# A change to a kernel

A Trainium2 kernel in raw Bass. Each change is traced through the code before it is run; then its result is given, and at the end why.

## The inputs

From the reference program:

~~~python
kernel_name = 'mk_decoder_postln_d2_seqx_r4_7ba172'
~~~

The reference program's inputs, by name, type and shape:

~~~text
x: float32 [8, 256, 256]
ctx_1024: float32 [8, 256, 256]
mask_BxS2_if1: int32 [8, 256]
L0_attn_wq: float32 [256, 256]
L0_attn_wk: float32 [256, 256]
L0_attn_wv: float32 [256, 256]
L0_attn_wg: float32 [256, 256]
L0_attn_wo: float32 [256, 256]
L0_attn_ln_w: float32 [256]
L0_attn_ln_b: float32 [256]
L0_xattn_Wq: float32 [256, 256]
L0_xattn_Wk: float32 [256, 256]
L0_xattn_Wv: float32 [256, 256]
L0_xattn_Wo: float32 [256, 256]
L0_ffn_norm_w: float32 [256]
L0_ffn_router_w: float32 [256, 8]
L0_ffn_w1: float32 [8, 256, 512]
L0_ffn_w3: float32 [8, 256, 512]
L0_ffn_w2: float32 [8, 512, 256]
L1_attn_WQ: float32 [256, 256]
L1_attn_WK: float32 [256, 256]
L1_attn_WV: float32 [256, 256]
L1_attn_WO: float32 [256, 256]
L1_xattn_Wq: float32 [256, 256]
L1_xattn_bq: float32 [256]
L1_xattn_Wk: float32 [256, 256]
L1_xattn_bk: float32 [256]
L1_xattn_Wv: float32 [256, 256]
L1_xattn_bv: float32 [256]
L1_xattn_Wp: float32 [256, 256]
L1_xattn_bp: float32 [256]
L1_ffn_gate_w: float32 [8, 256]
L1_ffn_gate_b: float32 [8]
L1_ffn_w1: float32 [8, 256, 256]
L1_ffn_b1: float32 [8, 256]
L1_ffn_w3: float32 [8, 256, 256]
L1_ffn_b3: float32 [8, 256]
L1_ffn_w2: float32 [8, 256, 256]
L1_ffn_b2: float32 [8, 256]
L1_ffn_ws1: float32 [512, 256]
L1_ffn_bs1: float32 [512]
L1_ffn_ws3: float32 [512, 256]
L1_ffn_bs3: float32 [512]
L1_ffn_ws2: float32 [256, 512]
L1_ffn_bs2: float32 [256]
~~~

## The kernel

This version passes the check below. Parts that the changes do not touch are left out, as marked.

~~~python
from contextlib import ExitStack
import numpy as np
import concourse.bass as bass
from concourse import mybir
F32 = mybir.dt.float32
BF16 = mybir.dt.bfloat16
F16 = mybir.dt.float16
I32 = mybir.dt.int32
ALU = mybir.AluOpType
ACT = mybir.ActivationFunctionType
AX = mybir.AxisListType
P = 128
NB = 8
S = 256
D = 256
H = 16
HD = D // H
KC = D // P
TPB = S // P
NT = NB * TPB
# ... lines 21 to 75 left out
    def __init__(self, eng, sem, base=0, per=0, i=0):
        self.eng, self.sem, self.base, self.per, self.i, self.n = eng, sem, base, per, i, 0
# ... lines 78 to 134 left out
        self.eng, self.sem, self.n = eng, sem, base
# ... lines 136 to 140 left out
STRIPS = 4
ROWS = P // STRIPS
PASSES = 3
def rows_of(r):
    return slice(ROWS * r, ROWS * (r + 1))
# ... lines 146 to 416 left out
def attention_block_0(nc, g, dram):
# ... lines 418 to 425 left out
    with nc.Block(no_gpsimd_drain=True) as block:
        @block.sync
        def _(sp):
            for b in range(NB):
                sp.dma_start(X[:, TPB * b:TPB * (b + 1), :], dram["x"][b].rearrange("(t p) d -> p t d", p=P)).then_inc(g.x_loaded[b], 16)
            for b in range(NB):
                if b >= CTX:
                    R.wait_full(sp, ("xV", b - CTX))
                sp.dma_start(g.CT[b % CTX][:], dram["ctxT"][b]).then_inc(g.context_loaded[b % CTX], 16)
            for c in range(KC):
                R.wait_full(sp, ("sO", NB - 2, c))
            for e in AHEAD:
                sp.dma_start(g.EXPERTS[:, e * 2 * EXPERT // 3:(e + 1) * 2 * EXPERT // 3], dram["wa_0"][e]).then_inc(g.w_loaded, 16)
        @block.gpsimd
        def _(pool):
            pool.dma_start(g.MASKK[:], dram["maskT"]).then_inc(g.mask_loaded, 16)
# ... lines 442 to 445 left out
            pool.dma_start(g.MASKI[:], dram["mask"].partition_broadcast(P)).then_inc(g.mask_loaded, 16)
# ... lines 447 to 499 left out
        def _(act):
            for name, t in (("wq5", g.WF), ("ident", g.IDENT), ("identb", g.IDENTB), ("deck", g.DECK), ("decq", g.DECQ), ("pair", g.PAIR), ("hiddenb", g.HIDB),
                            ("two", g.TWO), ("lnwb", g.LNWB)):
                act.dma_start(t[:], dram[name].partition_broadcast(P) if name == "lnwb" else dram[name]).then_inc(g.loaded[name], 16)
                if name == "wq5":
                    for n in "kv":
                        act.dma_start(g.W[n][:], dram["a0" + n]).then_inc(g.context_w_loaded, 16)
            for n in "qo":
                act.dma_start(g.W[n][:], dram["a0" + n]).then_inc(g.attn_w_loaded, 16)
# ... lines 509 to 588 left out
        def _(dve):
# ... lines 590 to 640 left out
            def quantised_input(b):
                level(dve, chain, g.XN[:], g.INV[:], g.XS[:])
# ... lines 643 to 910 left out
                    project_features(("K", b0), KREF)
                if b2 is not None:
                    project_tokens(("rP", b2), ("rZ", b2), OREF, g.ZQT)
                if b1 is not None:
                    retention_values(b1, 0)
                if b3 is not None:
                    shifts(pe, g, b3)
                if b4 is not None:
                    softmax_values(pe, g, b4, 0)
                if b1 is not None:
                    retention_values(b1, 1)
                if b3 is not None:
                    weight_scores(pe, g, b3, 2)
    g.attended = NB
    g.stats["out"].used = NB
    g.rp_base = g.xb_base = g.km_base = 0
    g.ctx_base = 0
def settle(eng, g):
    eng.sem_inc(g.settled, 1)
E = 8
TILES = 2 * NT + E - 1
XSLOTS = 4
PEELED = 3
SCATTER_LAG = 6
BT = 4
BLOCKS = NT // BT
AHEAD_BLOCKS = 3
QUARTERS = 4
QT = NT // QUARTERS
def moe_layer(nc, g, dram, out, layer):
    with ExitStack() as scope:
        def ab(name, shape, dt=F32):
            return scope.enter_context(nc.sbuf_tensor(f"{name}_{layer}", shape, dt))
        FH = (512, 256)[layer]
        g.FH, g.FC = FH, FH // P
        if layer == 0:
            room = Room(g.EXPERTS)
# ... lines 948 to 954 stand in the diff
            g.GATE = [ab(f"GATE{n}", [P, NT]) for n in range(2)]
        token_statistics(g, ab)
        g.IDX, g.SIDX, g.EXP = ab("IDX", [P, TILES], I32), ab("SIDX", [P, TILES], I32), ab("EXP", [P, TILES], I32)
        if layer == 0:
            g.X0, g.NORMW, g.SQ = ab("X0", [P, NT, D]), ab("NORMW", [P, KC]), ab("SQ", [P, NT])
        else:
            g.BCOL = ab("BCOL", [P, E, 2 * FH // P])
        for turn in range(2 - layer):
            with ExitStack() as buffers:
                route_buffers(nc, g, buffers, layer, turn)
                route_tokens(nc, g, dram, layer, turn)
            with ExitStack() as buffers:
                tile_buffers(nc, g, buffers, layer)
                expert_tiles(nc, g, dram, out, layer, turn)
            g.moe += 1
def token_statistics(g, ab):
    g.TST, g.TMV, g.TVE, g.TRSTD = ab("TST", [P, NT, 6]), ab("TMV", [P, NT, 2]), ab("TVE", [P, NT]), ab("TRSTD", [P, NT])
def route_buffers(nc, g, scope, layer, turn):
    def ab(name, shape, dt=F32):
        return scope.enter_context(nc.sbuf_tensor(f"{name}_{g.moe}", shape, dt))
    g.ZNT = g.ZNT_1 if layer else g.NORMED_T
    if turn:
        room = ab("ROOM", [P, 4 * QT * D])
        g.SQUARES = room[:].rearrange("p (t d) -> p t d", t=NT)
        g.places = quarter_places(room[:]) + quarter_places(g.NORMED.rearrange("p t d -> p (t d)"))
    g.TMAX, g.LOGIT, g.SCORE = ab("TMAX", [P, NT]), ab("LOGIT", [P, NT, E]), ab("SCORE", [P, NT, E])
    g.RANK, g.LEFT, g.TOP = ab("RANK", [P, NT, E]), ab("LEFT", [P, NT, E]), ab("TOP", [P, NT])
    g.CHOSEN, g.BOTH = ab("CHOSEN", [P, 2, NT, E]), ab("BOTH", [P, NT, E], BF16)
    g.PAIRS, g.SUMS = ab("PAIRS", [P, 2, NT, E]), ab("SUMS", [P, 2, NT])
    g.TOTAL, g.TILE, g.UPTO, g.CUM, g.BASE = ab("TOTAL", [P, E]), ab("TILE", [P, E]), ab("UPTO", [P, E, E]), ab("CUM", [P, E]), ab("BASE", [P, E])
    g.PLACE, g.PF, g.PJ = ab("PLACE", [P, NT, E]), ab("PF", [P, 2, NT]), ab("PJ", [P, 2, NT])
    g.PJH, g.PSH = ab("PJH", [P, 2, NT], F16), ab("PSH", [P, 2, NT], F16)
    g.ROW1, g.ROWS1, g.NONE = ab("ROW1", [P, TILES]), ab("ROWS1", [P, TILES]), ab("NONE", [P, TILES])
    g.OJ = ab("OJ", [P, 2, TILES, NT], F16)
    g.OS = room[:, 0:P * NT].bitcast(F16).rearrange("p (n s t) -> p n s t", n=2, t=NT) if turn else ab("OS", [P, 2, P, NT], F16)
    g.LE, g.ENDED = ab("LE", [P, TILES, E]), ab("ENDED", [P, TILES])
    g.LGT = ab("LGT", [P, BT * P])
    if layer == 0:
        g.ZN = g.NORMED
# ... lines 994 to 1000 stand in the diff
        g.CWS, g.CWT = ab("CWS", [P, NT, 3, ROWS], BF16), ab("CWT", [3 * ROWS, NT * P], BF16)
def quarter_places(room):
    room = room.rearrange("p (k n t d) -> p k n t d", k=2, n=2, t=QT)
    return [room[:, k, :, :, :] for k in range(2)]
def tile_buffers(nc, g, scope, layer):
    def ab(name, shape, dt=F32):
        return scope.enter_context(nc.sbuf_tensor(f"{name}_{g.moe}", shape, dt))
    g.YS = ab("YS", [P, XSLOTS, D])
    g.ROWS_T, g.SLT, g.HH = ab("ROWS_T", [P, 2, KC, P]), ab("SLT", [P, 2, g.FC, P]), ab("HH", [P, 2, g.FC, P])
    place = ab("PLACE_G", [P, 4 * QT * D])
    g.BT, g.WCUR = ab("BT", [P, 2, 2 * g.FC]), place[:, 0:2 * KC * 2 * g.FH].rearrange("p (k c n) -> p k c n", k=2, c=KC)
    if layer == 1:
        g.places = quarter_places(place[:]) + quarter_places(ab("PLACE_H", [P, 4 * QT * D])[:])
ROUTE_CONST = E * E + E + P + 2 * TILES + NT
def route_constants():
    rows = [np.tril(np.ones((E, E))).reshape(-1), E - np.arange(E), np.arange(P), np.arange(TILES), NT * P + 1 + np.arange(TILES) % 2]
    same = np.tile(np.concatenate(rows), (P, 1))
    token = np.arange(NT)[None, :] * P + np.arange(P)[:, None] + 1
    return np.concatenate([same, token], axis=1).astype(np.float32)
PLACE_STEPS = 8, 3
def route_tokens(nc, g, dram, layer, turn):
    R, X = g.ring, g.X
    k = g.moe + 1
    first_load = layer == 1 or turn == 0
    gathered = layer == 0 and turn == 1
    FC = 4
    left = range(AHEAD_BLOCKS if layer == 1 else 0, BLOCKS)
    names = [("lg",)] if layer == 1 else []
    for b in left:
        names += [("zT", b, c) for c in range(KC)]
        if b == 1 and layer == 0:
            names += [("lg",)]
    names += [("lt",)]
    if layer == 1:
        for n in range(BLOCKS):
            for f in range(FC):
                names += [("h1", n, f), ("h3", n, f)]
# ... lines 1038 to 1058 left out
    def logits(pe, blocks):
        for c in range(KC):
            for b in blocks:
# ... lines 1062 to 1066 left out
                last = pe.matmul(R.bank(("lg",))[rows_of(b), :], g.RWN[:, c, :], g.ZNT[:, c, BT * P * b:BT * P * (b + 1)], start=(c == 0), stop=(c == KC - 1))
# ... lines 1068 to 1109 left out
    def pieces_of_bias(dve, step):
        dve.wait_ge(g.pieces_loaded, 16)
        step(dve.memset(g.CWS[:], 0.0))
        for j in range(3):
            own = slice(ROWS * j, ROWS * (j + 1))
# ... lines 1115 to 1193 left out
    def shared_vector(dve, step, places):
# ... lines 1195 to 1200 left out
        for n in range(BLOCKS):
            for f in range(FC):
# ... lines 1203 to 1206 left out
                for _ in range(PLACE_STEPS[0] if n == 0 and f == FC - 1 else PLACE_STEPS[1] if n else 0):
                    next(places, None)
            if n == BLOCKS - 1:
                for _ in places:
# ... lines 1211 to 1225 left out
    def shared_tensor(pe):
        def output(n):
            R.wait_all_drained(pe, [("h3", n, f) for f in range(FC)])
            for p in range(BT // 2):
                R.wait_free(pe, ("o", n, p))
                for t in range(2):
                    for f in range(FC):
                        pe.matmul(R.bank(("o", n, p))[:, D * t:D * (t + 1)], g.HT[n % 2][:, f, (2 * p + t) * P:(2 * p + t + 1) * P],
                                  g.W2[:, D * f:D * (f + 1)], start=(f == 0), stop=False)
                    at = (BT * n + 2 * p + t) * P
                    last = pe.matmul(R.bank(("o", n, p))[:, D * t:D * (t + 1)], g.CWT[:, at:at + P], g.B2S[:], start=False, stop=True)
                R.filled(last, ("o", n, p))
        pe.wait_ge(g.shared_loaded, 48)
        pe.wait_ge(g.bias_loaded, 32)
        for n in range(BLOCKS):
            for f in range(FC):
                for which, wt in (("h1", g.W1), ("h3", g.W3)):
                    R.wait_free(pe, (which, n, f))
                    for c in range(KC):
                        at = (c * FC + f) * P
                        last = pe.matmul(R.bank((which, n, f)), wt[:, at:at + P], g.ZNT[:, c, BT * P * n:BT * P * (n + 1)], start=(c == 0), stop=(c == KC - 1))
                    R.filled(last, (which, n, f))
            if n == 0:
                count(pe)
                pe.wait_ge(g.gates_ready, 1)
                for b in range(BLOCKS):
                    R.wait_free(pe, ("gT", b))
                    for t in range(BT):
                        last = pe.matmul(R.bank(("gT", b))[0:3 * ROWS, P * t:P * (t + 1)], g.CWS[:, BT * b + t, :, :].rearrange("p j k -> p (j k)"), g.IDENTB[:], start=True, stop=True)
                    R.filled(last, ("gT", b))
            if n == 1:
                R.wait_all_drained(pe, [("gT", b) for b in range(BLOCKS)])
            if n == BLOCKS - 1:
                lists(pe)
            if n:
                output(n - 1)
        output(BLOCKS - 1)
    with nc.Block(no_gpsimd_drain=True) as block:
# ... lines 1264 to 1270 stand in the diff
                sp.dma_start(g.TRIB[:], dram["earlier"]).then_inc(g.router_loaded, 16)
                if layer == 0:
                    sp.dma_start(g.NORMW[:], dram["normw"]).then_inc(g.router_loaded, 16)
# ... lines 1274 to 1281 stand in the diff
                    sp.dma_start(g.WA[:, e, :, :].rearrange("p c n -> p (c n)"), dram[f"wa_{layer}"][e]).then_inc(g.w_loaded, 16)
                sp.dma_start(g.WB[:, e, :, :].rearrange("p c n -> p (c n)"), dram[f"wb_{layer}"][e]).then_inc(g.w_loaded, 16)
            if layer == 1:
                for b in range(BLOCKS):
                    store_rows(sp, X, b)
            if first_load:
                for e in range(E):
                    load(e)
            if turn:
                token_loads(sp, g, 0)
            sp.wait_ge(g.rows_stored, k * BLOCKS * 16)
        @block.gpsimd
        def _(pool):
            if layer == 0:
                for b in range(BLOCKS):
                    tiles = slice(BT * b, BT * (b + 1))
# ... lines 1298 to 1304 stand in the diff
            pool.wait_ge(g.idx_ready, k)
            pool.wait_ge(g.rows_stored, k * BLOCKS * 16)
            for j in range(XSLOTS):
                gather_rows(pool, g, j)
        @block.scalar
        def _(act):
            for b in left:
                if turn:
                    act.wait_ge(g.g_used, b + 1)
                if layer == 0:
                    for t in range(BT * b, BT * (b + 1)):
                        last = act.activation(g.SQUARES[:, t, :], X[:, t, :], ACT.Square, scale=D ** -0.5, accum_out=g.SQ[:, t:t + 1])
                    last.then_inc(g.squares_summed, 1)
                for c in range(KC):
                    if layer or turn or c == 0:
                        copy_transposed(act, b, c)
            R.wait_full(act, ("lg",))
            R.drained(act.activation(g.LGT[:], R.bank(("lg",)), ACT.Copy), ("lg",))
            if layer == 0:
                for b in range(BLOCKS):
                    act.wait_ge(g.rms_ready, (k - 1) * BLOCKS + b + 1)
                    for t in range(BT * b, BT * (b + 1)):
                        last = act.activation(g.ZN[:, t, :], X[:, t, :], ACT.Copy, scale=g.TRSTD[:, t:t + 1])
                    last.then_inc(g.zn_ready, 1)
                    act.wait_ge(g.zn_ready, (k - 1) * BLOCKS + b + 1)
                    store_rows(act, g.ZN, b)
            act.wait_ge(g.logits_ready, k)
            act.activation(g.SCORE[:], g.LOGIT[:], ACT.Exp).then_inc(g.scores_exp, 1)
            if layer == 1:
                act.wait_ge(g.bias_loaded, 32)
                for n in range(BLOCKS):
                    for f in range(FC):
                        at = n * FC + f
                        R.wait_full(act, ("h1", n, f))
                        R.drained(act.activation(g.SL[:, at % RING, :], R.bank(("h1", n, f)), ACT.Silu, bias=g.BIAS[:, 0, f:f + 1]), ("h1", n, f))
                    if n == 0:
                        for b in range(BLOCKS):
                            R.wait_full(act, ("gT", b))
                            R.drained(act.activation(g.CWT[:, BT * P * b:BT * P * (b + 1)], R.bank(("gT", b))[0:3 * ROWS, :], ACT.Copy), ("gT", b))
        @block.vector
        def _(dve):
            step = Steps(dve, g.dve_step, g.dve_base)
            if k == 1:
                step(dve.memset(g.TPOW[:], -0.5))
            def mean_squares(b):
                tiles = slice(BT * b, BT * (b + 1))
# ... lines 1351 to 1357 stand in the diff
                    dve.tensor_copy(g.RWN[:, :, 0:E], g.RW[:]).then_inc(g.rwn_ready, 1)
            if first_load:
                step(dve.memset(g.RWN[:], 0.0))
            if layer == 1:
                router_weights()
                pieces_of_bias(dve, step)
            if layer == 0 and turn == 0:
                for b in range(BLOCKS):
                    copy_transposed(dve, b, 1)
                    mean_squares(b)
                    if b == 1:
                        router_weights()
            elif layer == 0:
                for b in range(BLOCKS):
                    token_sums(dve, g, step, 0, b)
# ... lines 1373 to 1379 stand in the diff
            logit = g.LOGIT[:].rearrange("p (b t) e -> p b t e", b=BLOCKS)
            if layer == 0:
                dve.wait_ge(g.rms_ready, k * BLOCKS)
                R.drained(dve.tensor_tensor(logit, scores, g.TRSTD[:].rearrange("p (b t) -> p b t", b=BLOCKS).unsqueeze(3).broadcast_to(by_block), ALU.mult), ("lt",))
            else:
                R.drained(dve.tensor_tensor(logit, scores, g.ROW[:].unsqueeze(1).unsqueeze(1).broadcast_to(by_block), ALU.add), ("lt",))
            R.wait_drained(dve, ("lt",))
            step(dve.tensor_reduce(g.TMAX[:], g.LOGIT[:], AX.X, ALU.max))
            dve.tensor_tensor(g.LOGIT[:], g.LOGIT[:], spread(g.TMAX[:]), ALU.subtract).then_inc(g.logits_ready, 1)
            dve.wait_ge(g.logits_ready, k)
            top_two(dve, step)
            if layer == 1:
                chosen_sums(dve, step)
                gates(dve, step)
                step(dve.tensor_tensor(g.SCORE[:], g.SCORE[:], spread(g.TMAX[:]), ALU.mult))
                dve.wait_ge(g.chosen_ready, k)
                step(dve.memset(g.CW[:], 1.0))
                step(dve.tensor_tensor(g.CW[:, :, 0:E], g.SCORE[:], g.BOTH[:], ALU.mult))
                pieces_of_gates(dve, step)
            places = place_pairs(dve, step)
            if layer == 1:
                shared_vector(dve, step, places)
            for _ in places:
                pass
            if layer == 0:
                make_lists(dve, step)
                chosen_sums(dve, step)
                gates(dve, step)
            g.dve_base += step.n
        @block.tensor
        def _(pe):
            for b in left:
                if turn:
                    pe.wait_ge(g.g_used, b + 1)
                for c in range(KC):
                    R.wait_free(pe, ("zT", b, c))
                    for t in range(BT):
                        last = pe.transpose(R.bank(("zT", b, c))[:, P * t:P * (t + 1)], X[:, BT * b + t, P * c:P * (c + 1)], g.IDENT[:])
# ... lines 1418 to 1428 left out
def gather_rows(pool, g, j):
    pool.indirect_dma_start(g.XS[:, j % XSLOTS, :], None, g.rows_dram, bass.IndirectOffsetOnAxis(ap=g.IDX[:, j:j + 1], axis=0)).then_inc(g.xs_loaded[j % XSLOTS], 16)
PIECES = ((0, 2), (2, 4), (4, 8), (8, 12), (12, 16))
def token_loads(sp, g, r):
    sp.wait_ge(g.y_free, XSLOTS + (r + 1) * TILES)
    for k, (first, end) in enumerate(PIECES):
        q, t = divmod(first, QT)
        for n in range(2):
            at = (NT * n + first) * P
            sp.dma_start(g.places[q][:, n, t:t + end - first, :], g.y_dram[at:at + (end - first) * P, :].rearrange("(t p) d -> p t d", p=P)).then_inc(g.g_loaded[k], 16)
def token_sums(dve, g, step, r, q):
    X = g.X
    for k, (first, end) in enumerate(PIECES):
        if first // QT == q:
            dve.wait_ge(g.g_loaded[k], (r + 1) * 32)
            for t in range(first, end):
                last = dve.scalar_tensor_tensor(X[:, t, :], g.places[q][:, 0, t - QT * q, :], g.GATE[0][:, t:t + 1], X[:, t, :], ALU.mult, ALU.add)
            step(last)
            for t in range(first, end):
                last = dve.scalar_tensor_tensor(X[:, t, :], g.places[q][:, 1, t - QT * q, :], g.GATE[1][:, t:t + 1], X[:, t, :], ALU.mult, ALU.add)
    last.then_inc(g.g_used, 1)
def quarter_statistics(dve, g, step, r, q):
    X, own, tiles = g.X, range(QT * q, QT * (q + 1)), slice(QT * q, QT * (q + 1))
# ... lines 1452 to 1460 left out
def quarter_root(pool, g, layer, q):
    tiles = slice(QT * q, QT * (q + 1))
    pool.wait_ge(g.fvar_ready, layer * QUARTERS + q + 1)
    pool.tensor_tensor(g.TRSTD[:, tiles], g.TVE[:, tiles], g.TPOW[:, tiles], ALU.pow).then_inc(g.frstd_ready, 1)
def quarter_normalised(dve, g, layer, q):
    X = g.X
    dve.wait_ge(g.frstd_ready, layer * QUARTERS + q + 1)
    for t in range(QT * q, QT * (q + 1)):
        ins = dve.tensor_scalar(X[:, t, :], X[:, t, :], g.TMV[:, t, 0:1], g.TRSTD[:, t:t + 1], ALU.subtract, ALU.mult)
        if t % 2:
            ins.then_inc(g.final_ready, 1)
def expert_tiles(nc, g, dram, out, layer, turn):
# ... lines 1473 to 1477 left out
    assert LOOPED % XSLOTS == 0 and XSLOTS % 2 == 0 and PEELED >= 2
    def turns(slot):
        return (TILES - slot + XSLOTS - 1) // XSLOTS
    def each_tile(eng, body, extra):
        for c in range(PEELED):
            body(0, c)
        with eng.Fori(0, LOOPED // XSLOTS) as i:
            for v in range(XSLOTS):
# ... lines 1486 to 1490 left out
    def tile(i, c):
        return i * XSLOTS + c
    def slot_use(i, c, slot):
        return i + (c // XSLOTS + r * turns(slot))
    with nc.Block(no_gpsimd_drain=True) as block:
        @block.gpsimd
        def _(pool):
            def residual(q):
                tiles = slice(QT * q, QT * (q + 1))
# ... lines 1500 to 1503 left out
            def gather(j):
                pool.wait_ge(g.t_full, base + j - XSLOTS + 1)
# ... lines 1506 to 1508 left out
            def scatter(j):
# ... lines 1510 to 1512 left out
                pool.indirect_dma_start(g.y_dram, bass.IndirectOffsetOnAxis(ap=g.SIDX[:, j:j + 1], axis=0), g.YS[:, j % XSLOTS, :], None).then_inc(g.y_stored[j % XSLOTS], 16)
            def landed(j):
                pool.wait_ge(g.y_stored[j % XSLOTS], (slot_use(0, j, j % XSLOTS) + 1) * 16)
                pool.sem_inc(g.y_free, 1)
            for j in range(TILES + SCATTER_LAG):
                if XSLOTS <= j < TILES:
# ... lines 1519 to 1529 left out
        def _(sp):
            if layer == 0 and turn == 1:
                sp.wait_ge(g.t_full, base + 2 * XSLOTS)
                for n in "kvqo":
                    sp.dma_start(g.W[n][:], dram["a1" + n]).then_inc(g.one_loaded, 16)
                for name, t in (("rowmask", g.RM), ("block", g.BLK)):
                    sp.dma_start(t[:], dram[name]).then_inc(g.one_loaded, 16)
                sp.dma_start(g.LB[:], dram["linb"].partition_broadcast(P)).then_inc(g.one_loaded, 16)
                for n in "qkvp":
                    sp.dma_start(g.LW[n][:], dram["l" + n]).then_inc(g.one_loaded, 16)
            if layer == 1:
                token_loads(sp, g, r)
                for j in range(NT // 2):
                    sp.wait_ge(g.final_ready, NT // 2 + j + 1)
                    sp.dma_start(out.rearrange("b (t p) d -> p (b t) d", p=P)[:, 2 * j:2 * j + 2, :], X[:, 2 * j:2 * j + 2, :]).then_inc(g.stored, 16)
                sp.wait_ge(g.stored, 16 * (NT // 2))
        @block.scalar
        def _(act):
# ... lines 1548 to 1568 left out
            def results(i, c):
                slot = c % XSLOTS
# ... lines 1571 to 1580 left out
            if r == 0:
                act.sem_inc(g.y_free, XSLOTS)
            each_tile(act, body, 2)
        @block.vector
        def _(dve):
            def weights(i, c):
# ... lines 1587 to 1606 left out
            def body(i, c):
                if there(i, c):
                    weights(i, c)
# ... lines 1610 to 1622 left out
        def _(pe):
            def expert(i, c):
                return pe.value_load(g.EXP[0:1, bass.ds(tile(i, c), 1)], min_val=0, max_val=E - 1)
            def weights(w, e, c, n0, n1):
                return w[:, bass.ds(e, 1), c, n0:n1].rearrange("p a n -> p (a n)")
            def rows(i, c):
                slot = c % XSLOTS
# ... lines 1630 to 1632 left out
                for n in range(KC):
                    last = pe.transpose(T[c % 2][:, P * n:P * (n + 1)], g.XS[:, slot, P * n:P * (n + 1)], g.IDENT[:])
# ... lines 1635 to 1646 left out
            def outputs(i, c, e):
# ... lines 1648 to 1651 left out
                for f in range(FC):
                    last = pe.matmul(O[c % 2][:, 0:D], g.HH[:, c % 2, f, :], weights(g.WB, e, f, 0, D), start=(f == 0), stop=(f == FC - 1))
# ... lines 1654 to 1710 left out
        if b2 is not None:
            names += [("sO", b2, 0), ("sO", b2, 1)]
        if b3 is not None:
            names += [("lQ", b3)]
    names += [("zT", AHEAD_BLOCKS - 1, c) for c in range(KC)]
    return names
def transposed_ahead(pe, g, b):
    R = g.banks
    pe.wait_ge(g.normed, BT // TPB * (b + 1))
    for c in range(KC):
        R.wait_free(pe, ("zT", b, c))
        for t in range(BT):
            last = pe.transpose(R.bank(("zT", b, c))[:, P * t:P * (t + 1)], g.X[:, BT * b + t, P * c:P * (c + 1)], g.IDENT[:])
        R.filled(last, ("zT", b, c))
def copied_ahead(act, g, b):
    R = g.banks
    for c in range(KC):
        R.wait_full(act, ("zT", b, c))
        R.drained(act.activation(g.ZNT_1[:, c, BT * P * b:BT * P * (b + 1)], R.bank(("zT", b, c)), ACT.Copy), ("zT", b, c))
def attention_block_1(nc, g, dram):
    R, X = g.banks, g.X
    R.plan(tenants_1(), 1)
    g.hidden = lambda b: g.HIDB[:]
    g.queries = lambda b: g.QS[b % 2]
    g.keys = lambda b: g.KS[b % 2]
    g.values = lambda b: g.VS[b % 2]
    g.padded = False
    KV = P + HPC
    GROUPS = TPB * H
    def tiles(b):
        return X[:, TPB * b:TPB * (b + 1), :]
    with nc.Block(no_gpsimd_drain=True) as block:
        @block.sync
        def _(sp):
            token_loads(sp, g, 1)
            for b in range(NB):
                if b >= SLOTS:
# ... lines 1748 to 1753 stand in the diff
            def residual(b):
                pool.wait_ge(g.x1_ready, b + 1)
                pool.tensor_tensor(g.XP[b % 2][:], g.XB[b % 2][:], g.LB[:, 3:4, :].broadcast_to([P, TPB, D]), ALU.add).then_inc(g.xp_ready, 1)
            for q in range(2):
                quarter_root(pool, g, 0, q)
            for turn in range(NB + 4):
                b0, b1, b2, b3, b4 = stages(turn, 5)
                if b1 is not None:
                    later_weights(pool, g, b1, 2, 0)
                    later_weights(pool, g, b1, 1, 0)
                    later_weights(pool, g, b1, 0, 1)
                if b3 is not None:
                    residual(b3)
                if b1 is not None:
                    later_weights(pool, g, b1, 1, 1)
                if b4 is not None:
                    inverse_root(pool, g, "two", b4)
                if turn in (1, 2):
                    quarter_root(pool, g, 0, turn + 1)
                if b0 is not None:
                    later_weights(pool, g, b0, 2, 1)
                if b1 is not None:
                    inverse_root(pool, g, "one", b1)
                if b0 is not None:
                    later_weights(pool, g, b0, 0, 0)
        @block.scalar
        def _(act):
            act.wait_ge(g.v_cleared, 1)
            def exponent(b, t, shifted, done):
                act.wait_ge(shifted, b + 1)
                act.activation(t[:], t[:], ACT.Exp).then_inc(done, 1)
            for turn in range(NB + 5):
                b0, b1, b2, b3, b4, b5 = stages(turn, 6)
                if b1 is not None:
                    copy_bank(act, g, ("K", b1), g.KS[b1 % 2][:])
                    copy_values(act, g, ("V", b1), g.VS[b1 % 2])
                if b0 is not None:
# ... lines 1791 to 1823 left out
        def _(dve):
# ... lines 1825 to 1891 left out
            def linear_out(b):
# ... lines 1893 to 1896 left out
                if b:
                    dve.wait_ge(g.normed, b)
                R.drained(dve.tensor_tensor(g.YP[:], R.bank(name).rearrange("p (t d) -> p t d", t=TPB), g.XP[b % 2][:], ALU.add), name)
                R.wait_drained(dve, name)
            def linear_norm(b):
                centred(dve, g, "two", b, g.YP, tiles(b)).then_inc(g.normed, 1)
# ... lines 1903 to 1963 left out
        def _(pe):
# ... lines 1965 to 2014 left out
            for turn in range(NB + 5):
# ... lines 2016 to 2018 left out
                if b0 is not None:
                    pe.wait_ge(g.final_ready, b0 + 1)
# ... lines 2021 to 2077 left out
def build(nc, dram, out):
    with ExitStack() as ctx:
        g = Buffers()
        def sb(name, shape, dt=F32):
            return ctx.enter_context(nc.sbuf_tensor(name, shape, dt))
        def sem(name):
            return ctx.enter_context(nc.semaphore(name))
        def slots(name, shape, dt=F32):
            return [sb(f"{name}{s}", shape, dt) for s in range(SLOTS)]
        psum = ctx.enter_context(nc.psum_tensor("psum", [P, 8, 512], F32))
# ... lines 2088 to 2092 left out
        g.shift_ready, g.gates_made, g.cleared, g.vr_cleared, g.pad_ready, g.mid_ready = (sem(n) for n in ("shift_ready", "gates_made", "cleared", "vr_cleared", "pad_ready", "mid_ready"))
        g.context_loaded, g.context_w_loaded = [sem(f"context_loaded{k}") for k in range(CTX)], sem("context_w_loaded")
        g.attended = 0
        (g.x1_ready, g.xp_ready, g.v_cleared, g.k_shifted, g.q_shifted, g.k_exp, g.q_exp, g.k_ready) = (sem(n) for n in
            ("x1_ready", "xp_ready", "v_cleared", "k_shifted", "q_shifted", "k_exp", "q_exp", "k_ready"))
        g.one_loaded = sem("one_loaded")
        g.o_drained = [sem("output0_drained"), sem("output1_drained")]
        g.X = sb("X", [P, NT, D])
        g.IDENT = sb("IDENT", [P, P])
        g.IDENTB, g.HIDB, g.TWO, g.PAIR, g.HALF = sb("IDENTB", [P, P], BF16), sb("HIDB", [P, P], BF16), sb("TWO", [P, P], BF16), sb("PAIR", [P, 2]), sb("HALF", [P, NB])
        g.x_loaded = [sem(f"x_loaded{b}") for b in range(NB)]
        names = ("wq5", "deck", "decq", "ident", "identb", "pair", "hiddenb", "two", "lnwb")
        g.loaded = {n: sem(f"{n}_loaded") for n in names}
        g.ws_ready = sem("ws_ready")
        g.xstat_ready = sem("xstat_ready")
        g.xvar_ready = sem("xvar_ready")
        g.xrstd_ready = sem("xrstd_ready")
        g.xq_ready = sem("xq_ready")
        g.mask_loaded = sem("mask_loaded")
        g.attn_w_loaded = sem("attn_w_loaded")
        g.settled = sem("settled")
        g.pool_step = sem("pool_step")
        g.dve_step = sem("dve_step")
        g.masked, g.weights_masked = [sem(f"masked{n}") for n in range(PASSES)], [sem(f"weights_masked{n}") for n in range(PASSES)]
        g.pv_done = sem("pv_done")
        g.zstat_ready = sem("zstat_ready")
        g.zq_ready = sem("zq_ready")
        g.residual_ready = sem("residual_ready")
        g.stored = sem("stored")
        g.router_loaded = sem("router_loaded")
        g.bias_loaded = sem("bias_loaded")
        g.pieces_loaded = sem("pieces_loaded")
        g.squares_summed, g.squares_ready, g.rwn_ready, g.tables_ready = (sem(n) for n in ("squares_summed", "squares_ready", "rwn_ready", "tables_ready"))
        g.rms_ready = sem("rms_ready")
        g.fvar_ready = sem("fvar_ready")
        g.frstd_ready = sem("frstd_ready")
        g.zn_ready = sem("zn_ready")
        g.logits_ready = sem("logits_ready")
# ... lines 2131 to 2137 stand in the diff
        g.w_loaded = sem("w_loaded")
        g.shared_loaded = sem("shared_loaded")
        g.rows_stored = sem("rows_stored")
        g.chosen_ready = sem("chosen_ready")
        g.onehot_ready = sem("onehot_ready")
        g.t_full, g.t_drained = sem("t_full"), sem("t_drained")
        g.h1_full, g.h3_full, g.o_full = sem("h1_full"), sem("h3_full"), sem("o_full")
        g.silu_ready, g.hb_ready, g.hh_ready, g.w_ready = sem("silu_ready"), sem("hb_ready"), sem("hh_ready"), sem("w_ready")
        g.y_ready, g.y_free, g.g_used = sem("y_ready"), sem("y_free"), sem("g_used")
        g.xs_loaded = [sem(f"xs_loaded{n}") for n in range(XSLOTS)]
        g.y_stored = [sem(f"y_stored{n}") for n in range(XSLOTS)]
        g.g_loaded, g.idx_ready = [sem(f"g_loaded{n}") for n in range(len(PIECES))], sem("idx_ready")
        g.pv_base, g.o_base, g.rstd_base, g.exp_base = WEIGHTS, 1, 0, 0
        g.moe = g.scopes = 0
        g.TPOW = sb("TPOW", [P, NT])
        g.rows_dram = nc.dram_tensor("rows", (NT * P, D), F32, kind="Internal").ap()
        g.y_dram = nc.dram_tensor("results", (2 * NT * P + 2, D), F32, kind="Internal").ap()
        with ExitStack() as weights:
            g.SHARED_01 = weights.enter_context(nc.sbuf_tensor("SHARED_01", [P, 2 * NT * D], F32))
            g.GATE = [weights.enter_context(nc.sbuf_tensor(f"GATE{n}_01", [P, NT], F32)) for n in range(2)]
            with ExitStack() as experts:
                g.EXPERTS = experts.enter_context(nc.sbuf_tensor("EXPERTS", [P, E * EXPERT], F32))
                with ExitStack() as scope:
                    setup_buffers(nc, g, scope)
# ... lines 2162 to 2168 stand in the diff
            moe_layer(nc, g, dram, out, 1)
EXPERT = 3 * KC * 512
class Room:
    def __init__(self, region, first=0):
        self.region, self.at = region, first
    def __call__(self, name, shape, dt=F32):
        size = int(np.prod(shape[1:])) // (1 if dt == F32 else 2)
        part = self.region[:, self.at:self.at + size]
        assert self.at + size <= self.region.shape[1], name
        self.at += size
        part = part if dt == F32 else part.bitcast(dt)
        if len(shape) == 2:
            return part
        names = "abcd"[:len(shape) - 1]
        return part.rearrange(f"p ({' '.join(names)}) -> p {' '.join(names)}", **{n: k for n, k in zip(names, shape[1:])})
def shared_places(g):
    shared = g.SHARED_01
    g.NORMED = shared[:, 0:NT * D].rearrange("p (t d) -> p t d", t=NT)
    g.NORMED_T = shared[:, NT * D:2 * NT * D].rearrange("p (c t) -> p c t", c=KC)
    at = 0
    def part(size):
        nonlocal at
        at += size
        return shared[:, at - size:at]
    g.W = {n: part(KC * D).rearrange("p (c d) -> p c d", c=KC) for n in "qkvo"}
    g.LW = {n: part(KC * D).rearrange("p (c d) -> p c d", c=KC) for n in "qkvp"}
    g.LB, g.BLK, g.RM = part(4 * D).rearrange("p (n d) -> p n d", n=4), part(P), part(2 * HPC).rearrange("p (n h) -> p n h", n=2)
def linear_buffers(nc, g, scope):
    def ab(name, shape, dt=F32):
        return scope.enter_context(nc.sbuf_tensor(name + "_1", shape, dt))
    softmax_buffers(g, ab)
    token_statistics(g, lambda name, shape: ab(name + "_N", shape))
    g.places = quarter_places(ab("PLACE_I", [P, 4 * QT * D])[:]) + quarter_places(ab("PLACE_J", [P, 4 * QT * D])[:])
    g.PTS = ab("PTS", [P, PASSES, STRIPS, 2 * S])
    g.KS, g.VS = [ab(f"KS{p}", [P, KC, S]) for p in range(2)], [ab(f"VS{p}", [P, TPB, H, PAD]) for p in range(2)]
    g.CT = [ab(f"CT{k}", [P, KC, S]) for k in range(SLOTS)]
    g.stats = {kind: statistics(g, ab, kind) for kind in ("one", "two")}
    g.LT, g.QXT, g.LOT = (ab(n, [P, KC, S]) for n in ("LT", "QXT", "LOT"))
    g.KE, g.QE, g.QN, g.YL, g.YP = (ab(n, [P, TPB, D]) for n in ("KE", "QE", "QN", "YL", "YP"))
    g.XP = [ab(f"XP{p}", [P, TPB, D]) for p in range(2)]
    g.GK, g.GQ = ab("GK", [P, TPB * H]), ab("GQ", [P, TPB * H])
    g.VA, g.KVS = [ab(f"VA{p}", [P, TPB, KC, P + 1]) for p in range(2)], ab("KVS", [P, KC, P + HPC])
    g.DI = ab("DI", [P, TPB, KC, HPC])
def statistics(g, ab, kind):
    s = Buffers()
    s.parts, s.mean, s.var, s.root = ab("PARTS" + kind, [P, TPB, 6]), ab("MEAN" + kind, [P, TPB, 2]), ab("VAR" + kind, [P, TPB]), ab("ROOT" + kind, [P, TPB])
    s.var_ready, s.root_ready, s.used = g.var_done[kind], g.root_done[kind], 0
    return s
def softmax_buffers(g, ab):
    g.QS = [ab(f"QS{p}", [P, KC, 2, S]) for p in range(2)]
    g.XB = [ab(f"XB{p}", [P, TPB, D]) for p in range(3)]
    g.MX, g.MP, g.MT = ab("MX", [P, TPB, KC, 2, STRIPS]), ab("MP", [P, TPB, H, ROWS], BF16), ab("MT", [P, STRIPS, S], BF16)
    g.LATE = ab("LATE", [P, NB * S])
    g.OTS = g.LATE[:, 0:STRIPS * S].rearrange("p (q t) -> p q t", q=STRIPS)
    g.OTT = g.LATE[:, STRIPS * S:STRIPS * S + KC * S].rearrange("p (c t) -> p c t", c=KC)
    g.YS = g.LATE[:, STRIPS * S + KC * S:NB * S].rearrange("p (t d) -> p t d", t=TPB)
    g.YF, g.RC, g.XT = ab("YF", [P, TPB, D]), ab("RC", [P, TPB, H]), ab("XT", [P, KC, S])
def setup_buffers(nc, g, scope):
    def ab(name, shape, dt=F32):
        return scope.enter_context(nc.sbuf_tensor(name, shape, dt))
    room, other = Room(g.EXPERTS), Room(g.SHARED_01)
    g.KS, g.VS = room("KS", [P, NB, KC, S]), room("VS", [P, NB, TPB, H, PAD])
    g.PTR = room("PTR", [P, PASSES, STRIPS, 2 * S])
    g.KR, g.QR, g.VR = room("KR", [P, KC, S]), room("QR", [P, KC, 2, S]), room("VR", [P, TPB, H, PAD])
    g.W = {n: room(f"W{n}", [P, KC, D]) for n in "qkvo"}
    softmax_buffers(g, ab)
    g.CT = [room(f"CT{k}", [P, KC, S]) for k in range(CTX)]
    g.LNWB, g.XQ, g.XQT = room("LNWB", [P, 2, D]), other("XQ", [P, TPB, D], BF16), other("XQT", [P, KC, S], BF16)
    shared, g.OTR, g.DECK = other("SHARED", [P, SHARED]), other("OTR", [P, STRIPS, S]), other("DECK", [P, KC, S])
    g.stats = {kind: statistics(g, ab, kind) for kind in ("y", "z", "mid", "out")}
    g.WQB = ab("WQB", [P, KC, 5 * D], BF16)
    g.DECQ = ab("DECQ", [P, KC, 2, S])
    g.ONES, g.MEAN = ab("ONES", [P, P]), ab("MEAN", [P, P])
    g.CP = ab("CP", [P, NB, SC], BF16)
    g.PADK, g.MASKK = ab("PADK", [P, NB, TPB]), ab("MASKK", [P, NB, TPB], I32)
    (g.WS, g.IW, g.SW, g.XM2, g.XVE, g.XRSTD, g.INV, g.XS, g.IW3) = (ab(n, [P, k])
        for n, k in (("WS", 5), ("IW", 5), ("SW", 5), ("XM2", NB), ("XVE", NB), ("XRSTD", NB), ("INV", TPB), ("XS", TPB), ("IW3", 3)))
# ... lines 2246 to 2256 left out
def layouts(a):
# ... lines 2258 to 2280 left out
    of = gamma[(np.arange(KC)[None, :] * HPC + head[:, None])]
# ... lines 2282 to 2287 left out
    m["two"] = mybir_bf16(np.repeat((np.arange(P) % ROWS < 2).astype(f)[:, None], P, axis=1))
# ... lines 2289 to 2296 left out
    m["router_0"], m["normw"] = chunks(a["L0_ffn_router_w"]), np.ascontiguousarray(a["L0_ffn_norm_w"].reshape(KC, P).T)
    m["router_1"], m["gate_b"] = chunks(a["L1_ffn_gate_w"].T), a["L1_ffn_gate_b"]
    m["bshared"] = np.stack([a[f"L1_ffn_bs{n}"].reshape(-1, P) for n in (1, 3)]).transpose(2, 0, 1)
    m["b13"] = np.concatenate([a["L1_ffn_b1"], a["L1_ffn_b3"]], axis=1).reshape(E, -1, P).transpose(2, 0, 1)
    m["b2"] = np.zeros((3, ROWS, D), f)
    for i in range(3):
        m["b2"][:, (E + 1) * i:(E + 1) * (i + 1)] = np.concatenate([a["L1_ffn_b2"], a["L1_ffn_bs2"][None]])
    m["b2"] = m["b2"].reshape(3 * ROWS, D)
# ... lines 2305 to 2313 left out
def kernel(**inputs):
# ... lines 2315 to 2318 left out
    dram = {k: nc.dram_tensor(f"in_{k}", v.shape, mybir.dt.from_np(v.dtype), kind="ExternalInput").ap() for k, v in arrays.items()}
    out = nc.dram_tensor("out", (NB, S, D), F32, kind="ExternalOutput").ap()
    build(nc, dram, out)
    r = run_bass_kernel_spmd(nc, [{f"in_{k}": v for k, v in arrays.items()}], core_ids=[0])
    return r.results[0]["out"]
~~~

## The check

Each version is built for the chip and then run in the instruction-level simulator with its race detector on. The run must end, and the outputs must be finite and agree with the reference within bounds. A version can fail by a data race, a semaphore race, a deadlock, NaN or inf, wrong values, a read of memory that it has not written, or a refusal by the build. The simulator fills memory that was never written with NaN and refuses most reads of bytes that still belong to an earlier tile.

## Change 1, to the kernel above

~~~diff
--- before.py
+++ after.py
@@ -948,7 +948,8 @@
             g.WA, g.WB = room("WA", [P, E, KC, 2 * FH]), room("WB", [P, E, FH // P, D])
         else:
             g.WA, g.WB = ab("WA", [P, E, KC, 2 * FH]), ab("WB", [P, E, FH // P, D])
-        g.RW, g.RWN, g.ROW, g.XS = ab("RW", [P, KC, E]), ab("RWN", [P, KC, ROWS]), ab("ROW", [P, E]), ab("XS", [P, XSLOTS, D])
+        g.RW = ab("RW", [P, KC, E]) if layer == 0 else g.RW_1
+        g.RWN, g.ROW, g.XS = ab("RWN", [P, KC, ROWS]), ab("ROW", [P, E]), ab("XS", [P, XSLOTS, D])
         g.CONST, g.TRIB = ab("CONST", [P, ROUTE_CONST]), ab("TRIB", [P, 2, P], BF16)
         g.ROWN, g.TILEN, g.TOKEN = ab("ROWN", [P, P, NT], F16), ab("TILEN", [P, TILES, NT], F16), ab("TOKEN", [P, NT], F16)
         if layer == 1:
@@ -994,7 +995,6 @@
         if turn == 0:
             g.SQUARES = g.ZN
     else:
-        g.W1, g.W3, g.W2 = ab("W1", [P, KC * 4 * P]), ab("W3", [P, KC * 4 * P]), ab("W2", [P, 4 * D])
         g.HT = [ab(f"HT{u}", [P, 4, 4 * P]) for u in range(2)]
         g.SL, g.BIAS, g.CW = ab("SL", [P, RING, 4 * P]), ab("BIAS", [P, 2, 4]), ab("CW", [P, NT, E + 1])
         g.B2, g.B2S, g.B2L = ab("B2", [3 * ROWS, D]), ab("B2S", [3 * ROWS, D], BF16), ab("B2L", [3 * ROWS, D], BF16)
@@ -1264,7 +1264,8 @@
         @block.sync
         def _(sp):
             if first_load:
-                sp.dma_start(g.RW[:], dram[f"router_{layer}"]).then_inc(g.router_loaded, 16)
+                if layer == 0:
+                    sp.dma_start(g.RW[:], dram["router_0"]).then_inc(g.router_loaded, 16)
                 if layer == 1:
                     sp.dma_start(g.ROW[:], dram["gate_b"].partition_broadcast(P)).then_inc(g.router_loaded, 16)
                 sp.dma_start(g.CONST[:], dram["route"]).then_inc(g.router_loaded, 16)
@@ -1274,8 +1275,6 @@
             if layer == 1:
                 sp.dma_start(g.BIAS[:], dram["bshared"]).then_inc(g.bias_loaded, 16)
                 sp.dma_start(g.B2[:], dram["b2"]).then_inc(g.pieces_loaded, 16)
-                for t, name in ((g.W1, "ws1"), (g.W3, "ws3"), (g.W2, "ws2")):
-                    sp.dma_start(t[:], dram[name]).then_inc(g.shared_loaded, 16)
                 sp.dma_start(g.BCOL[:], dram["b13"]).then_inc(g.bias_loaded, 16)
             def load(e):
                 if layer == 1 or e not in AHEAD:
@@ -1298,7 +1297,7 @@
                     pool.wait_ge(g.squares_ready, (k - 1) * BLOCKS + b + 1)
                     pool.tensor_tensor(g.TRSTD[:, tiles], g.SQ[:, tiles], g.TPOW[:, tiles], ALU.pow).then_inc(g.rms_ready, 1)
             if first_load:
-                pool.wait_ge(g.router_loaded, (4 if layer == 0 else 8) * 16)
+                pool.wait_ge(g.router_loaded, (4 if layer == 0 else 7) * 16)
                 pool.tensor_copy(g.TOKEN[:], token)
                 pool.tensor_copy(g.TILEN[:], tile_number.unsqueeze(2).broadcast_to([P, TILES, NT]))
                 pool.tensor_copy(g.ROWN[:], row_number.unsqueeze(2).broadcast_to([P, P, NT])).then_inc(g.tables_ready, 1)
@@ -1351,7 +1350,7 @@
                 dve.wait_ge(g.squares_summed, (k - 1) * BLOCKS + b + 1)
                 dve.tensor_scalar(g.SQ[:, tiles], g.SQ[:, tiles], RMS_EPS, None, ALU.add).then_inc(g.squares_ready, 1)
             def router_weights():
-                dve.wait_ge(g.router_loaded, (4 if layer == 0 else 8) * 16)
+                dve.wait_ge(g.router_loaded if layer == 0 else g.rw_loaded, (4 if layer == 0 else 1) * 16)
                 if layer == 0:
                     dve.tensor_tensor(g.RWN[:, :, 0:E], g.RW[:], g.NORMW[:].unsqueeze(2).broadcast_to([P, KC, E]), ALU.mult).then_inc(g.rwn_ready, 1)
                 else:
@@ -1373,7 +1372,7 @@
                     if b:
                         mean_squares(b - 1)
                 mean_squares(BLOCKS - 1)
-            dve.wait_ge(g.router_loaded, (4 if layer == 0 else 8) * 16)
+            dve.wait_ge(g.router_loaded, (4 if layer == 0 else 7) * 16)
             R.wait_full(dve, ("lt",))
             by_block = [P, BLOCKS, BT, E]
             scores = R.bank(("lt",)).rearrange("p (t b e) -> p b t e", t=BT, b=BLOCKS)[:, :, :, 0:E]
@@ -1748,6 +1747,9 @@
                     R.wait_full(sp, ("lV", b - SLOTS))
                     R.wait_full(sp, ("lK", b - SLOTS))
                 sp.dma_start(g.CT[b % SLOTS][:], dram["ctxT"][b]).then_inc(g.ctx_loaded[b % SLOTS], 16)
+            sp.dma_start(g.RW_1[:], dram["router_1"]).then_inc(g.rw_loaded, 16)
+            for t, name in ((g.W1, "ws1"), (g.W3, "ws3"), (g.W2, "ws2")):
+                sp.dma_start(t[:], dram[name]).then_inc(g.shared_loaded, 16)
         @block.gpsimd
         def _(pool):
             pool.wait_ge(g.one_loaded, 11 * 16)
@@ -2131,7 +2133,7 @@
         g.scores_exp = sem("scores_exp")
         g.gates_ready = sem("gates_ready")
         g.final_ready = sem("final_ready")
-        g.normed = sem("normed")
+        g.normed, g.rw_loaded = sem("normed"), sem("rw_loaded")
         g.lin_loaded = sem("lin_loaded")
         g.lin_ready = sem("lin_ready")
         g.ctx_loaded = [sem(f"ctx_loaded{s}") for s in range(SLOTS)]
@@ -2162,7 +2164,9 @@
                     attention_block_0(nc, g, dram)
                 shared_places(g)
                 moe_layer(nc, g, dram, out, 0)
-            g.ZNT_1 = g.SHARED_01[:, 0:KC * NT * P].rearrange("p (c n) -> p c n", c=KC)
+            room = Room(g.SHARED_01)
+            g.ZNT_1 = room("ZNT_1", [P, KC, NT * P])
+            g.W1, g.W3, g.W2, g.RW_1 = room("W1", [P, KC * 4 * P]), room("W3", [P, KC * 4 * P]), room("W2", [P, 4 * D]), room("RW_1", [P, KC, E])
             with ExitStack() as scope:
                 linear_buffers(nc, g, scope)
                 attention_block_1(nc, g, dram)
~~~

### Trace

1. The diff, in order.
- moe_layer: `g.RW` for layer 1 becomes `g.RW_1`. RWN, ROW and XS stay allocated.
- route_buffers: W1, W3 and W2 are no longer allocated for layer 1.
- Sync queue of route_tokens: the RW load is kept only for layer 0, and the three shared weight loads go.
- Pool wait on `router_loaded`: 8 becomes 7 for layer 1.
- router_weights: layer 1 waits on `g.rw_loaded` for 16.
- Vector wait before `lt`: 8 becomes 7.
- Sync queue of attention_block_1: four DMAs added at its end, into RW_1, W1, W3 and W2.
- build: new semaphore `rw_loaded`; `Room(g.SHARED_01)` hands out ZNT_1, W1, W3, W2 and RW_1.

2. Counts on `router_loaded`. Layer 0 turn 0 loads RW, CONST, TRIB and NORMW, which is 4 * 16 = 64. Layer 1 now loads ROW, CONST and TRIB, which adds 48 for 112 = 7 * 16. Both layer 1 waits ask for 112, the full total, so no partial increment can meet them. ROW is read only in the `lt` addition, after that wait. Closed.

3. `rw_loaded`. One DMA increments it by 16, and router_weights in layer 1 waits for 1 * 16 before `tensor_copy(g.RWN[:, :, 0:E], g.RW[:])`. `g.RW` is `g.RW_1`, whose bytes are written by that DMA under that name. In layer 0 the conditional still picks `router_loaded` at 64. Closed.

4. `shared_loaded`. Three DMAs give 48, and the tensor queue waits `pe.wait_ge(g.shared_loaded, 48)` before reading W1, W3 and W2. The increments have moved to an earlier block, but the value is kept and the count is unchanged. Closed by that wait.

5. Shapes and room. SHARED_01 has 2 * NT * D = 2 * 16 * 256 = 8192 floats per partition. ZNT_1 takes 2 * 16 * 128 = 4096, so 0 to 4096. W1 takes 2 * 4 * 128 = 1024, so 4096 to 5120. W3 takes 5120 to 6144, W2 (4 * 256) takes 6144 to 7168, and RW_1 (2 * 8) takes 7168 to 7184. The assertion in Room holds. ZNT_1 keeps its old range and shape. A two-dimensional part is returned as a plain slice, so `g.W1[:, at:at + P]` remains legal, and RW_1 is [128, 2, 8] as the old RW was. SBUF use falls, because W1, W3, W2 and RW no longer have storage of their own.

6. Who else owns SHARED_01 while attention_block_1 runs? shared_places gives parts from offset 0:
- W for q, k, v, o: 4 * 512 = 2048, so 0 to 2048.
- LW for q, k, v, p: 2048 to 4096.
- LB: 4 * 256 = 1024, so 4096 to 5120.
- BLK: 128, so 5120 to 5248.
- RM: starts at 5248, with 2 * HPC floats.

Nothing in linear_buffers gives these names new storage. The loads under `if layer == 0 and turn == 1` fill them with `one_loaded`, and Pool in attention_block_1 opens with `pool.wait_ge(g.one_loaded, 11 * 16)`: 4 W, 2 for RM and BLK, 1 LB and 4 LW make 11. These are live inputs of that block.

7. Overlap. W1 at 4096 to 5120 covers exactly LB. W3 at 5120 to 6144 covers BLK and the start of RM. W2 and RW_1, at 6144 and above, lie in the former NORMED_T tail, which belongs to an earlier phase.

8. When is LB last read? The Pool queue runs `residual(b3)` for each batch:
`pool.tensor_tensor(g.XP[b % 2][:], g.XB[b % 2][:], g.LB[:, 3:4, :].broadcast_to(...), ALU.add)`
The row used is LB index 3, floats 4096 + 768 = 4864 to 5120, inside W1. With b3 = turn - 3, residual(0) is at turn 3, residual(4) at turn 7 and residual(7) at turn 10. Each one waits `x1_ready` for b + 1, so the last waits for 8.

9. Does anything hold the new DMAs behind residual(7)? The Sync queue runs `token_loads(sp, g, 1)`, whose wait is on `y_free`, then loops b from 0 to 7. For b = 0 there is no tenant wait. For a middle b it waits for `lV` and `lK` of b - SLOTS full, and for b = 7 of 7 - SLOTS. It then issues the context load of batch 7 and goes straight to RW_1, W1, W3 and W2. The value of SLOTS is in omitted lines, but for any positive SLOTS the last wait names batch 6 or earlier. There is no wait on `xp_ready`, `x1_ready` or `normed`, and no wait for a batch 7 result.

10. Could the engine order supply the missing edge indirectly? A filled bank of an earlier batch is an event on TensorE, and it cannot imply that Pool has executed residual(7). Sync and Pool are separate instruction streams, and the Trainium skill's architecture overview says that engines run in parallel and synchronise only through semaphores. Its DMA page adds that a DMA engine waits on no semaphore itself; only the issuing sequencer does. So the W1 write can land before or during residual(7), with no edge either way.

11. Is the conflict perhaps harmless because the bytes match? No: LB holds `linb` and W1 holds `ws1`. If W1 lands first, residual adds weights of the shared expert in place of the output bias. BLK and RM are threatened by W3 in the same way, though their readers are in omitted lines. The completion semaphore `shared_loaded` is waited for only in the next layer, so it protects readers of W1 and not the earlier readers of LB.

12. ZNT_1 over W and LW is an older arrangement with unchanged offsets, and the diff adds no access there. The RW_1 and W2 writes touch floats above 6144, whose earlier users NORMED_T and ZN copies belong to blocks already left.

13. Weighing. The semaphore totals agree, the room fits and the new operands are legal. The fault is the W1 DMA over LB against Pool's residual reads, at least that of batch 7, with no ordering on any schedule. Wrong values would follow from it, but the race detector should meet the unordered pair first. The forecast is a data race in SBUF.

Verdict before the run: it fails with a data race (chance of passing: 3 in 100).

### Result

The version failed with a data race.

~~~text
RaceCondition: Single-core race (core 0)
WRITE(SHARED_01) without proper synchronization with prior op READ(SHARED_01) which is DVE instruction #1235, but this WRITE is only synchronized with DVE instructions through #1230. The current op is SDMA packets on HWDGE queue of SP (qSPDynamicHW) engines 0,1,2,3,4,5,6,7,8,9,10,11,12,13,14,15 (#76 on engine 0).
Prior Instruction I-9006 : DVE TensorTensor wait:S[place_full2]>=99 out=[dt.float32@VA1_1_set:[[516, 128], [129, 4], [1, 128]]] in=[dt.float32@psum_set+1024:[[4096, 128], [1, 512]], dt.float32@SHARED_01_set+4608:[[8192, 128], [0, 2], [1, 256]]] op=AluOpType.add  update:S[place_drained2]++1
Current Instruction I-7864 :  SP DMACopy out=[dt.float32@SHARED_01_set+4096:[[8192, 128], [1, 1024]]] in=[dt.float32@in_ws1_set:[[1024, 128], [1, 1024]]] queue=qSPDynamicHW mode=Copy oob_is_err=True cce_op=AluOpType.bypass single_packet=False ant_dge_precooked=True  update:S[shared_loaded]+=16
~~~

## Trying a fix

Steps 7 and 9 found this fault. The W1 write at SHARED_01+4096 covers LB; the reported reader is DVE #1235 at +4608, LB row 2, while synchronization reaches only #1230. W1 needs bytes outside SHARED_01; W3 must start past RM, leaving the early loads intact.

~~~diff
--- before.py
+++ after.py
@@ -2167,5 +2167,7 @@
             room = Room(g.SHARED_01)
             g.ZNT_1 = room("ZNT_1", [P, KC, NT * P])
-            g.W1, g.W3, g.W2, g.RW_1 = room("W1", [P, KC * 4 * P]), room("W3", [P, KC * 4 * P]), room("W2", [P, 4 * D]), room("RW_1", [P, KC, E])
+            g.W1 = weights.enter_context(nc.sbuf_tensor("W1_01", [P, KC * 4 * P], F32))
+            room = Room(g.SHARED_01, KC * NT * P + 4 * D + P + 2 * HPC)
+            g.W3, g.W2, g.RW_1 = room("W3", [P, KC * 4 * P]), room("W2", [P, 4 * D]), room("RW_1", [P, KC, E])
             with ExitStack() as scope:
                 linear_buffers(nc, g, scope)
~~~

W3, W2 and RW_1 need 2064 floats after 5248 + 2 * HPC; HPC is likely 8, so they end at 7328 of 8192, clear of LB, BLK and RM. W1 costs 1024 floats per partition, taken after EXPERTS is released. All counts stay. The risks are SBUF space beside linear_buffers, with some sizes left out, and a left-out wait in the next layer that relied on the old loads. Both look smaller than the fault now closed. Chance of passing: 85 in 100.

The patched version passed the check.

The pass bears out both the overlap and the layout, but the run did not try W1's move and the later room start separately (the patched version was not run on a chip). It cures the fault: the loads stay early, and no wait is added. It gives up W1's place in `SHARED_01`, for 1024 floats of its own. The forecast guessed `HPC`, which is unprinted; the room fits up to 440.

## Why change 1 failed

Deciding rule, from the message and the Trainium skill's architecture overview: engines run in parallel and are ordered only by semaphores. Before the change, W1, W3 and W2 had storage of their own and were loaded in the later block, so no load of theirs could meet a reader of LB. A chip would be exposed too, as `ws1` values could replace the bias (not run).

The trace in hindsight. The forecast was right. Steps 6, 7 and 9 decided it: W1 over LB, with Sync waits that stop short of the last batch. The reported reader is Vector; step 8 followed Pool on row 3 (+4864), a pair that the message does not name.

Step 7 is false in "the start of RM": RM starts at 5248 and holds 2 * HPC floats. The patched version's room fits only if RM ends by 6128, so W3, up to 6144, covered all of it. Step 12 is false in "ZN copies" above 6144: `g.ZN = g.NORMED` lies at 0 to 4096.

Step 8's turn numbers rest on the unprinted `stages`. Step 9's SLOTS is unprinted, but any positive value serves. The BLK and RM overlap of steps 7 and 11 is absent from the patched version, whose room starts where RM ends.

To carry over. When buffers move into a shared region and their loads move into an earlier block, list by offset every name still live there and its last reader on each engine. Then either place the buffers on bytes that none of those names holds, or check that the waits of the issuing queue, directly or through another engine, put the load after those readers. The load's own completion semaphore does not do that.
